# A change to a kernel

A Trainium2 kernel in raw Bass. Each change is traced through the code before it is run; then its result is given, and at the end why.

## The inputs

From the reference program:

~~~python
kernel_name = 'mk_flamingo_gated_d2_seqx_r8_3b70f5'
~~~

The reference program's inputs, by name, type and shape:

~~~text
x: float32 [32, 128, 128]
ctx_1024: float32 [32, 128, 128]
g_xattn: float32 [2]
g_ffn: float32 [2]
L0_xattn_ifgate_w: float32 [16, 384]
L0_xattn_ifgate_b: float32 [16]
L0_xattn_outnorm_w: float32 [128]
L0_ffn_W1: float32 [512, 128]
L0_ffn_b1: float32 [512]
L0_ffn_W2: float32 [128, 512]
L0_ffn_b2: float32 [128]
L1_ffn_gate_weight: float32 [8, 128]
L1_ffn_w1: float32 [8, 512, 128]
L1_ffn_b1: float32 [8, 512]
L1_ffn_w2: float32 [8, 128, 512]
L1_ffn_b2: float32 [8, 128]
~~~

## The kernel

This version passes the check below. Parts that the changes do not touch are left out, as marked.

~~~python
from contextlib import ExitStack
import concourse.bass as bass
import concourse.mybir as mybir
F32 = mybir.dt.float32
BF16 = mybir.dt.bfloat16
I32 = mybir.dt.int32
U32 = mybir.dt.uint32
ALU = mybir.AluOpType
ACT = mybir.ActivationFunctionType
AX = mybir.AxisListType.X
P = 128
B = 32
D = 128
NH, DH = 8, 16
HID = 512
NC = HID // P
E = 8
G4 = B // 4
TOK = B * P
KTH = 4 * 128 * 6
MAGIC = 12582912.0
BIG = 1e30
LN_EPS, NORM_EPS, BACKEND_EPS = 1e-5, 1e-6, 5e-5
GATE_CAP = 15.0
VW = DH + 1
RC = 32
NRC = P // RC
SHIFT = [31] + [29 - 2 * n for n in range(15)] + [0]
ROUNDS = len(SHIFT)
RW = P + 1
def program(nc, x, ctx_, g_x, g_f, if_w, if_b, on_w, a_w1, a_b1, a_w2, a_b2, gate_w, m_w1, m_b1, m_w2, m_b2, out):
    with ExitStack() as stack:
        def sb(name, shape, dt=F32):
            return stack.enter_context(nc.sbuf_tensor(name, shape, dt))
        def sem(name):
            return stack.enter_context(nc.semaphore(name))
        def dram(name, shape, dt):
            return nc.dram_tensor(name, shape, dt)
        xs = sb("xs", [P, B, D])
        cs = sb("cs", [P, B, D])
        xn_w1 = sb("xn_w1", [P, B * D])
        kT_w2 = sb("kT_w2", [P, B * D])
        A = sb("A", [P, 16384])
        Bm = sb("Bm", [P, 14848])
        slab = sb("slab", [P, 2048])
        slab2 = sb("slab2", [P, 512])
        PS = stack.enter_context(nc.psum_tensor("PS", [P, 8, 512], F32))
# ... lines 48 to 146 left out
        eT = sb("eT", [P, 2, B])
        aa_tmp = Bm[:, 10752:14848].rearrange("p (b d) -> p b d", b=B)
        wraw = slab[:, 0:1024].rearrange("p (s c) -> p s c", s=2)
        wcp = slab[:, 1024:2048].rearrange("p (s c) -> p s c", s=2)
        lg = A[:, 15360:15616].rearrange("p (b e) -> p b e", b=B)
        gts = A[:, 15616:15872].rearrange("p (b e) -> p b e", b=B)
        gtT = A[0:32, 15872:16128].rearrange("p (s t) -> p s t", s=2)
        sel = sb("sel", [P, 16])
        seli = sb("seli", [P, 16], U32)
        key, flip, top, step = (seli[:, k:k + 1] for k in range(4))
        cand, digit = seli[:, 4:7], seli[:, 8:11]
        ykept = Bm[:, 0:4096].rearrange("p (e c) -> p e c", e=E)
        gbias = Bm[:, 4096:8192]
        d_dram = dram("d_scratch", (B, P, P), F32).ap()
        r_dram = dram("r_scratch", (B, RW, RW), F32).ap()
        k_dram = dram("k_scratch", (B, P, P), BF16).ap()
        S = {n: sem(n) for n in (
            "pool_step", "dve_step", "act_step",
            "consts_made", "small_in", "b2_in", "small_turned", "small_kept", "tg_in_ready", "tg_ready",
            "csq_done", "bn_done", "ln_sqrt", "ln_done", "q_turned", "c_turned", "q_kept", "k_kept",
            "gates_summed", "gates_biased", "gates_capped", "nlf_ready", "cumsum_done", "a_ready", "a_turned",
            "m_ready", "m_turned", "m_tok_ready", "expnm_ready", "parts_ready", "mblk_ready", "vaug_ready",
# ... lines 169 to 176 left out
            "raw_turned", "raw_kept", "w_split",
            "x4_turned", "x4_kept", "x4_split", "logits_done", "count_ready", "count_all", "gates_ready", "late_added", "bias_added", "gb_kept",
            "gt_turned", "gt_kept", "gb_done", "gb_added", "h_ready", "h_gelu", "h_high", "h_low_even", "h_low_odd", "y_ready",
            "y_added", "stored")}
        x_in = [sem(f"x_in{c}") for c in range(4)]
        ctx_in = [sem(f"ctx_in{c}") for c in range(4)]
        d_in = [sem(f"d_in{c}") for c in range(2)]
        raw_in = [sem(f"raw_in{c}") for c in range(2)]
        def bank(n, a=0, b=512):
            return PS[:, n, a:b]
        def bankb(n):
            return PS[:, n, 0:256].bitcast(BF16)
        def g4(ap, g):
            return ap[:, 4 * g:4 * g + 4]
        def four(ap):
            return ap.rearrange("p (k t) -> p k t", k=4)
        def rep(ap, n):
            return ap.unsqueeze(1).to_broadcast([ap.shape[0], n, ap.shape[1]])
        def heads(m):
            return oall[:, bass.ds(m * 4, 4), :].rearrange("p b (h w) -> p (b h) w", h=NH)
        def last(ap, n):
            return ap.unsqueeze(2).to_broadcast([ap.shape[0], ap.shape[1], n])
        def raw_load(pool, n):
            if n < E:
                dst, src = four(wraw[:, n % 2, :]), m_w1[n].rearrange("(c p) d -> p c d", c=NC)
            else:
                dst, src = wraw[:, n % 2, :], m_w2[n - E]
            pool.dma_start(dst, src).then_inc(raw_in[n % 2], 16)
        def steps_out(sp, c):
            sp.wait_ge(S["k_cut"], c + 1)
            for q in range(4):
                sp.dma_start(k_dram[:, RC * c + 8 * q:RC * c + 8 * q + 8], ch_d[32 * q:32 * q + 32]).then_inc(S["k_out"], 16)
            sp.wait_ge(S["k_out"], 64 * (c + 1))
            sp.dma_start(kb[0:B, RC * c:RC * c + RC], k_dram[:, RC * c:RC * c + RC]).then_inc(S["k_in"], 16)
        def back_steps(dve, link, c):
# ... lines 212 to 215 left out
            dve.tensor_tensor(ch_g, r9[:, 0:8, 0:P], r9[:, 0:8, 1:RW], ALU.is_le)
            dve.tensor_tensor(ch_m, r9[:, 1:9, 0:P], ch_m, ALU.is_ge).then_inc(S["left_ready"], 1)
            dve.wait_ge(S["k_made"], c + 1)
            fl = lambda v: v.rearrange("p r j -> p (r j)")
# ... lines 220 to 226 left out
        def _(sp):
# ... lines 228 to 232 left out
            for c in range(4):
                sp.dma_start(xs[:, 8 * c:8 * c + 8], x[8 * c:8 * c + 8].rearrange("b t d -> t b d")).then_inc(x_in[c], 16)
                sp.dma_start(cs[:, 8 * c:8 * c + 8], ctx_[8 * c:8 * c + 8].rearrange("b t d -> t b d")).then_inc(ctx_in[c], 16)
                if c == 0:
# ... lines 237 to 250 left out
            for c in range(NRC):
                sp.wait_ge(S["row_done"], RC * (c + 1))
                lo = 0 if c == 0 else 1
                sp.dma_start(r_dram[:, RC * c + lo:RC * c + RC + 1], rring[0:B, c % 2, lo:RC + 1]).then_inc(S["r_out"], 16)
                if c + 2 < NRC:
                    sp.dma_start(dring[0:B, c % 2], d_dram[:, RC * (c + 2):RC * (c + 3)]).then_inc(d_in[c % 2], 16)
                sp.wait_ge(S["r_out"], 16 * (c + 1))
                if c >= 1:
                    sp.wait_ge(S["left_ready"], c)
                for q in range(4):
                    rows = r_dram[:, RC * c + 8 * q:RC * c + 8 * q + 9]
                    sp.dma_start(r9[32 * q:32 * q + 32], rows).then_inc(S["r9_in"], 16)
                if c >= 1:
                    steps_out(sp, c - 1)
            steps_out(sp, NRC - 1)
            for blk in range(2):
                sp.wait_ge(S["bias_added"], blk + 1)
                sp.dma_start(out[4 * blk:4 * blk + 4].rearrange("b t d -> t b d"), g4(xs, blk)).then_inc(S["stored"], 16)
            with sp.Fori(2, G4) as blk:
                sp.wait_ge(S["y_added"], blk * E + (E + 2))
                sp.dma_start(out[bass.ds(blk * 4, 4)].rearrange("b t d -> t b d"),
                             xs[:, bass.ds(blk * 4, 4)]).then_inc(S["stored"], 16)
            sp.wait_ge(S["stored"], 16 * G4)
        @block.gpsimd
        def _(pool):
            steps = [0]
            def link(ins):
                steps[0] += 1
                ins.then_inc(S["pool_step"], 1)
                pool.wait_ge(S["pool_step"], steps[0])
# ... lines 281 to 293 left out
            pool.affine_select(out=identb[:], in_=identb[:], compare_op=ALU.not_equal, fill=1.0, base=0, pattern=line, channel_multiplier=-1)
            pool.affine_select(out=tri[:], in_=tri[:], compare_op=ALU.is_ge, fill=0.0, base=0, pattern=line, channel_multiplier=-1)
            pool.affine_select(out=neg[:], in_=neg[:], compare_op=ALU.is_ge, fill=-BIG, base=0, pattern=line, channel_multiplier=-1).then_inc(S["consts_made"], 1)
            for c in range(4):
                pool.wait_ge(ctx_in[c], 16)
# ... lines 299 to 303 left out
            def slot_keys(g, k):
                pool.wait_ge(S["sc_ready"], g * 8 + (2 * k + 2))
                pool.tensor_copy(kslot[:, k % 2, :], kT[:, bass.ds(g * 512 + k * P, P)]).then_inc(S["kslot_ready"], 1)
            def squares(m):
                pool.wait_ge(S["o_kept"], m * 8 + 10)
                o3 = heads(m)[:, :, 0:DH]
                pool.tensor_tensor(osq[:, bass.ds(m * 512, 512)].rearrange("p (m w) -> p m w", w=DH), o3, o3, ALU.mult).then_inc(S["osq_done"], 1)
            def chain(ins, m, i):
                ins.then_inc(S["onto_step"], 1)
                pool.wait_ge(S["onto_step"], m * 3 + i)
            def normed(m):
                pool.wait_ge(S["osum_done"], m + 1)
                t = osq[:, bass.ds(m * 512, 512)]
                f = fin[:, 1, bass.ds(m * 32, 32)]
                chain(pool.tensor_tensor(f, f, mhalf[:], ALU.pow), m, 1)
                chain(pool.tensor_tensor(t.rearrange("p (m w) -> p m w", w=DH), heads(m)[:, :, 0:DH], last(f, DH), ALU.mult), m, 2)
            def onto(m):
                t4 = four(osq[:, bass.ds(m * 512, 512)])
                chain(pool.tensor_tensor(t4, t4, rep(onw_b[:], 4), ALU.mult), m, 3)
                row = xs[:, bass.ds(m * 4, 4), :]
                pool.tensor_tensor(row, row, t4, ALU.add).then_inc(S["x2_ready"], 1)
            for g in range(G4):
                slot_keys(g, 0)
# ... lines 327 to 336 left out
            pool.wait_ge(S["ln_done"], 2 * G4)
            pool.tensor_tensor(xs[:], xs[:], rep(ab2_b[:], B), ALU.add).then_inc(S["b2_added"], 1)
            raw_load(pool, 0)
            raw_load(pool, 1)
            pool.wait_ge(S["dsum_done"], G4)
            for n in range(2 * E):
                wh, wl = (w1h, w1l) if n < E else (w2h, w2l)
                pool.wait_ge(S["raw_kept"], n + 1)
                if n + 2 < 2 * E:
# ... lines 346 to 350 left out
            link(pool.memset(scanmask[:, :, 0:1], 0.0))
            for c in range(NRC):
                pool.wait_ge(S["left_ready"], c + 1)
                link(pool.tensor_tensor(ch_k, rep(iota2[:], 8), ch_g, ALU.subtract))
                pool.tensor_tensor(ch_k, ch_k, ch_m, ALU.mult).then_inc(S["k_made"], 1)
            def low(blk, e, c):
                pool.wait_ge(S["h_high"], blk * (E * NC) + (e * NC + c + 1))
                pool.tensor_tensor(hl[:, e % 2, c, :], hf[:, c, :], hh[:, e % 2, c, :], ALU.subtract)\
                    .then_inc(S["h_low_even" if c % 2 == 0 else "h_low_odd"], 1)
            for e in range(E):
                for c in range(NC):
                    low(0, e, c)
            with pool.Fori(1, G4) as blk:
                for e in range(E):
                    for c in range(0, NC, 2):
                        low(blk, e, c)
        @block.scalar
        def _(act):
            steps = [0]
            def link(ins):
                steps[0] += 1
                ins.then_inc(S["act_step"], 1)
                act.wait_ge(S["act_step"], steps[0])
            def ln(n):
                for h in range(2):
                    act.wait_ge(S["bn_done"], 2 * n + h + 1)
                    act.activation(lnt[:, 5, 16 * h:16 * h + 16], lnt[:, 4, 16 * h:16 * h + 16], ACT.Sqrt, bias=cst[:, 0:1]).then_inc(S["ln_sqrt"], 1)
            act.sem_inc(S["exp_done"], 2)
            act.sem_inc(S["o_kept"], 2)
            act.sem_inc(S["h_gelu"], 4)
            act.wait_ge(S["tg_in_ready"], 1)
            act.activation(tg[:], tgr[:], ACT.Tanh).then_inc(S["tg_ready"], 1)
# ... lines 383 to 386 left out
            for g in range(G4):
                act.wait_ge(S["c_turned"], g + 1)
                act.activation(kT[:, 512 * g:512 * g + 512], bank(2 + g % 2), ACT.Copy).then_inc(S["k_kept"], 1)
            act.wait_ge(S["gates_biased"], 1)
            act.activation(pre, pre, ACT.Tanh, scale=1.0 / GATE_CAP).then_inc(S["gates_capped"], 1)
# ... lines 392 to 399 left out
            with act.Fori(0, G4) as g:
                def keep(m):
                    act.wait_ge(S["av_done"], g * 8 + (m + 3))
                    o = 2 * VW * (m % 2)
                    own = PS[:, 6 + m % 2, o:o + 4 * 7 * VW].rearrange("p (j w) -> p j w", j=4)[:, :, 0:VW]
                    act.activation(oall[:, bass.ds(g * 4 + m // 2, 1), 4 * VW * (m % 2):4 * VW * (m % 2) + 4 * VW]
                                   .rearrange("p b (j w) -> p (b j) w", j=4), own, ACT.Copy).then_inc(S["o_kept"], 1)
                for k in range(4):
                    for half in range(2):
# ... lines 409 to 424 left out
            for n in range(2):
                act.wait_ge(S["wq_turned"], n + 1)
                dst = w1q if n == 0 else w2q.rearrange("p c d -> p (c d)")
                act.activation(dst, bankb(5 + n), ACT.Copy).then_inc(S["wq_kept"], 1)
            for nb in range(G4):
                act.wait_ge(S["xq_turned"], nb + 1)
                act.activation(xqT[:, 512 * nb:512 * nb + 512], bankb(nb % 2), ACT.Copy).then_inc(S["xqT_kept"], 1)
                for c in range(NC):
                    act.wait_ge(S["ffn1_done"], NC * nb + c + 1)
# ... lines 434 to 440 left out
            for g in range(G4 + 1):
                if g < G4:
                    act.wait_ge(S["x3T_turned"], g + 1)
                    if g >= 2:
                        act.wait_ge(S["dsum_done"], g - 1)
                    act.activation(xT2[:, g % 2, :], bank(g % 2), ACT.Copy, scale=-2.0)
                    act.activation(xTsq[:, g % 2, :], bank(g % 2), ACT.Square).then_inc(S["x3T_kept"], 1)
                if g >= 1:
                    act.wait_ge(S["dsq_ready"], g)
                    act.activation(g4(dist, g - 1), g4(dsq, g - 1), ACT.Sqrt).then_inc(S["dist_ready"], 1)
            for n in range(2 * E):
                if n >= 2:
                    act.wait_ge(S["w_split"], n - 1)
                act.wait_ge(S["raw_turned"], n + 1)
                act.activation(wcp[:, n % 2, :], bank(4 + n % 2), ACT.Copy).then_inc(S["raw_kept"], 1)
            ln(3)
            for g in range(G4):
                act.wait_ge(S["x4_turned"], g + 1)
                if g >= 2:
                    act.wait_ge(S["logits_done"], g - 1)
                    act.wait_ge(S["x4_split"], g - 1)
                act.activation(x4f[:, g % 2, :], bank(g % 2), ACT.Copy).then_inc(S["x4_kept"], 1)
            def gelu(blk, e):
                for c in range(NC):
                    act.wait_ge(S["h_ready"], blk * (E * NC) + (e * NC + c + 1))
                    act.wait_ge(S["h_low_even" if c % 2 == 0 else "h_low_odd"], blk * (2 * E) + (2 * e + c // 2 + 1))
                    b1 = small_t[:, 48 + e * NC + c:49 + e * NC + c]
                    act.activation(hf[:, c, :], bank(c), ACT.Gelu_apprx_tanh, bias=b1).then_inc(S["h_gelu"], 1)
            def keep_y(e):
                act.wait_ge(S["y_ready"], e + 3)
                act.activation(ykept[:, e, :], bank(4 + e % 2), ACT.Copy).then_inc(S["y_added"], 1)
            gelu(0, 0)
            for e in range(1, E):
                gelu(0, e)
                keep_y(e - 1)
            gelu(1, 0)
            keep_y(E - 1)
            for e in range(1, E + 2):
                if e - 1 < G4:
                    act.wait_ge(S["gt_turned"], e)
                    act.activation(gtT[:, (e - 1) % 2, :], PS[0:32, 6, 0:P], ACT.Copy).then_inc(S["gt_kept"], 1)
                if e >= 2:
                    act.wait_ge(S["gb_done"], e - 1)
                    act.activation(gbias[:, 512 * (e - 2):512 * (e - 1)], bank(7), ACT.Copy).then_inc(S["gb_kept"], 1)
                if e < E:
                    gelu(1, e)
            with act.Fori(2, G4) as blk:
                for e in range(E):
                    gelu(blk, e)
        @block.vector
        def _(dve):
            steps = [0]
            def link(ins):
                steps[0] += 1
                ins.then_inc(S["dve_step"], 1)
                dve.wait_ge(S["dve_step"], steps[0])
            def ts(out, a, s1, s2, op0, op1=ALU.bypass):
                return dve.tensor_scalar(out, a, s1, s2, op0, op1)
            def ln_stats(n, h):
                w = slice(16 * h, 16 * h + 16)
                t = lambda k: lnt[:, k, w]
                dve.tensor_tensor(t(0), bns[:, w, 1], bns[:, w, 4], ALU.add)
                dve.tensor_tensor(t(1), bns[:, w, 1], bns[:, w, 4], ALU.subtract)
                link(dve.tensor_tensor(t(2), bns[:, w, 2], bns[:, w, 5], ALU.add))
                ts(t(3), t(0), 0.5, None, ALU.mult)
                link(dve.tensor_tensor(t(6), t(1), t(1), ALU.mult))
                link(ts(t(6), t(6), 0.25, None, ALU.mult))
                dve.scalar_tensor_tensor(out=t(4), in0=t(2), scalar=1.0 / D, in1=t(6), op0=ALU.mult, op1=ALU.add).then_inc(S["bn_done"], 1)
            def ln_scales(n, h):
                w = slice(16 * h, 16 * h + 16)
                dve.wait_ge(S["ln_sqrt"], 2 * n + h + 1)
                link(dve.reciprocal(lnt[:, 7, w], lnt[:, 5, w]))
            def ln_apply(h, src, dst):
                for b in range(16 * h, 16 * h + 16):
                    ins = ts(dst[:, b, :], src[:, b, :], lnt[:, 3, b:b + 1], lnt[:, 7, b:b + 1], ALU.subtract, ALU.mult)
                    if b % 4 == 3:
                        ins.then_inc(S["ln_done"], 1)
            def ln(n, src, dst, src_ready=None):
                for h in range(2):
                    for b in range(16 * h, 16 * h + 16):
                        if src_ready is not None:
                            src_ready(b)
                        ins = dve.bn_stats(bns[:, b, :], src[:, b, :])
                    link(ins)
                    ln_stats(n, h)
                for h in range(2):
                    ln_scales(n, h)
                    ln_apply(h, src, dst)
            def spread(n):
                dve.wait_ge(S["mm_turned"], n + 1)
                link(dve.tensor_reduce(gq[0:2, 0:1], PS[0:2, 7, 0:P], AX, ALU.max))
                ts(gq[0:2, 2:4], identf[0:2, 0:2], gq[0:2, 0:1], None, ALU.mult).then_inc(S["mm_global"], 1)
                dve.wait_ge(S["mm_spread"], n + 1)
                link(dve.tensor_copy(mm[:, 2:4], bank(7, P, P + 2)))
            def affine(o):
                q = lambda k: qs[:, o + k:o + k + 1]
                link(dve.tensor_tensor(q(0), mm[:, 2:3], mm[:, 3:4], ALU.add))
                link(ts(q(1), q(0), 1.0 / 255.0, 1e-8, ALU.mult, ALU.max))
                link(dve.reciprocal(q(0), q(1)))
                link(ts(q(2), q(0), mm[:, 3:4], MAGIC, ALU.mult, ALU.add))
                link(ts(q(2), q(2), MAGIC, -128.0, ALU.subtract, ALU.add))
                link(ts(q(2), q(2), -128.0, 127.0, ALU.max, ALU.min))
                ts(q(3), q(2), -1.0, MAGIC + 127.0, ALU.mult, ALU.add)
                link(ts(q(2), q(2), -1.0, MAGIC - 128.0, ALU.mult, ALU.add))
            dve.sem_inc(S["prod_done"], 2)
            dve.sem_inc(S["y_added"], 2)
            dve.sem_inc(S["h_low_odd"], 2)
# ... lines 548 to 572 left out
            def x_here(b):
                if b % 8 == 0:
                    dve.wait_ge(x_in[b // 8], 16)
# ... lines 576 to 597 left out
            arep = A[:, 12288:13312].rearrange("p (b r h) -> p b r h", b=B, r=4)
            dve.tensor_copy(arep, a_tok.unsqueeze(2).to_broadcast([P, B, 4, NH])).then_inc(S["a_ready"], 1)
            for j in range(2):
                dve.wait_ge(S["a_turned"], j + 1)
# ... lines 602 to 622 left out
            def weights_of(g, k, half):
                u = g * 8 + (2 * k + half)
                dve.wait_ge(S["exp_done"], u + 3)
                dve.wait_ge(S["sc_ready"], u + 5)
                dve.wait_ge(S["av_done"], u + 1)
                dve.tensor_tensor(smat[:, half, :].rearrange("p (j c) -> p j c", j=2),
                                  decay[:, half, :].rearrange("p (j c) -> p j c", j=2),
                                  PS[:, 2 + 2 * half:4 + 2 * half, 0:256], ALU.mult).then_inc(S["prod_done"], 1)
            def slot_queries(g, k):
                dve.wait_ge(S["sc_ready"], g * 8 + (2 * k + 2))
                for r in range(2):
                    ins = ts(qslot[:, k % 2, r], qT[:, bass.ds(g * 512 + k * P, P)], pm[:, r:r + 1], None, ALU.mult)
                ins.then_inc(S["qslot_ready"], 1)
            def divisors(m):
                f = lambda k: fin[:, k, bass.ds(m * 32, 32)]
                dve.wait_ge(S["o_kept"], m * 8 + 10)
                s3 = heads(m)[:, :, DH:VW]
                chain(dve.scalar_tensor_tensor(out=f(0).unsqueeze(2), in0=s3, scalar=-1.0, in1=s3, op0=ALU.mult, op1=ALU.max), m, 1)
                chain(dve.scalar_tensor_tensor(out=f(0), in0=f(0), scalar=4 * BACKEND_EPS,
                                              in1=expnm[:].rearrange("p b h -> p (b h)")[:, bass.ds(m * 32, 32)],
                                              op0=ALU.add, op1=ALU.max), m, 2)
                dve.scalar_tensor_tensor(out=f(2), in0=f(0), scalar=NORM_EPS, in1=f(0), op0=ALU.mult, op1=ALU.mult)
            def mean_squares(m):
                f = lambda k: fin[:, k, bass.ds(m * 32, 32)]
                dve.wait_ge(S["osq_done"], m + 1)
                chain(dve.tensor_reduce(f(1), osq[:, bass.ds(m * 512, 512)].rearrange("p (m w) -> p m w", w=DH), AX, ALU.add), m, 3)
                dve.scalar_tensor_tensor(out=f(1), in0=f(1), scalar=1.0 / DH, in1=f(2), op0=ALU.mult, op1=ALU.add).then_inc(S["osum_done"], 1)
            def x_stats(m):
                dve.wait_ge(S["x2_ready"], m + 1)
                for k in range(4):
                    dve.bn_stats(bns[:].rearrange("p b s -> p (b s)")[:, bass.ds(m * 24 + 6 * k, 6)],
                                 xs[:].rearrange("p b d -> p (b d)")[:, bass.ds(m * 512 + P * k, P)])
            def x_range(m, w):
                op = ALU.max if w == 0 else ALU.min
                return dve.tensor_reduce(hmm[:, w, bass.ds(m * 4, 4)], xs[:, bass.ds(m * 4, 4), :], AX, op)
            def chain(ins, m, i):
                ins.then_inc(S["norm_step"], 1)
                dve.wait_ge(S["norm_step"], m * 3 + i)
# ... lines 661 to 665 left out
            def group(g, norm=True, stats=True, more=True):
# ... lines 667 to 678 left out
                if not norm:
                    dve.wait_ge(S["w_scaled"], 1)
                    link(ts(wtmp, wtmp, MAGIC - 127.0, MAGIC + 127.0, ALU.max, ALU.min))
                    ts(wqb, wtmp, MAGIC, None, ALU.subtract).then_inc(S["wq_ready"], 1)
                weights_of(g, 2, 0)
                slot_queries(g, 3)
# ... lines 685 to 713 left out
            link(dve.tensor_tensor(four(t), four(t), rep(onw_b[:], 4), ALU.mult))
            dve.tensor_tensor(g4(xs, m), g4(xs, m), four(t), ALU.add).then_inc(S["x2_ready"], 1)
            ln_stats(1, 0)
            x_stats(m)
# ... lines 718 to 731 left out
            link(dve.tensor_tensor(qs[:, 12:13], qs[:, affine_x + 1:affine_x + 2], qs[:, 0:1], ALU.mult))
            dve.tensor_tensor(ab2_b[:], ab2_b[:], tg[:, 2:3].to_broadcast([P, D]), ALU.mult).then_inc(S["scale_ready"], 1)
            dve.wait_ge(S["wq_turned"], 2)
            ln_apply(1, xs, xn)
            for c in range(4):
                v = xn_w1[:, 1024 * c:1024 * c + 1024]
                dve.wait_ge(S["x_scaled"], c + 1)
                link(ts(v, v, qs[:, affine_x + 2:affine_x + 3], qs[:, affine_x + 3:affine_x + 4], ALU.max, ALU.min))
                ts(xq[:, 1024 * c:1024 * c + 1024], v, MAGIC, None, ALU.subtract).then_inc(S["xq_ready"], 1)
            for nb in range(G4):
                dve.wait_ge(S["gelu_done"], NC * (nb + 1))
# ... lines 743 to 747 left out
            link(dve.tensor_reduce(mm[:, 4:5], hmm[:, 1, :], AX, ALU.min))
            ts(mm[:, 1:2], mm[:, 4:5], -1.0, None, ALU.mult).then_inc(S["mm_ready"], 1)
            spread(2)
            affine_h = 24
# ... lines 752 to 755 left out
            def add2(nb):
                dve.wait_ge(S["ffn2_done"], nb + 1)
                dve.scalar_tensor_tensor(out=g4(xs, nb), in0=four(bank(nb % 2)), scalar=qs[:, 13:14], in1=g4(xs, nb),
                                         op0=ALU.mult, op1=ALU.add).then_inc(S["ffn2_added"], 1)
            dve.wait_ge(S["b2_added"], 1)
            for nb in range(G4):
                v = hid[:, :, 512 * nb:512 * nb + 512]
                dve.wait_ge(S["h_scaled"], nb + 1)
                link(ts(v, v, qs[:, affine_h + 2:affine_h + 3], qs[:, affine_h + 3:affine_h + 4], ALU.max, ALU.min))
                ts(hq[:, :, 512 * nb:512 * nb + 512], v, MAGIC, None, ALU.subtract).then_inc(S["hq_ready"], 1)
                if nb >= 1:
                    add2(nb - 1)
# ... lines 768 to 793 left out
            for i in reversed(range(P)):
                if i % RC == RC - 1:
                    dve.wait_ge(S["k_in"], 16 * NRC)
                dve.scalar_tensor_tensor(out=rowm[:], in0=iota2[0:B], scalar=ee[:, i + 1:i + 2], in1=kb[0:B, i, :],
                                         op0=ALU.is_le, op1=ALU.mult, accum_out=ee[:, i:i + 1]).then_inc(S["track_done"], 1)
                dve.wait_ge(S["track_done"], P - i)
            dve.wait_ge(S["e_turned"], 1)
            link(dve.tensor_copy(eT[:], bank(0, 0, 2 * B).rearrange("p (w b) -> p w b", w=2)))
            for g in range(G4):
                for b in range(4 * g, 4 * g + 4):
                    ins = ts(pathm[:, b, :], iota2[:], eT[:, 1, b:b + 1], None, ALU.is_le)
                link(ins)
                for b in range(4 * g, 4 * g + 4):
                    ins = dve.scalar_tensor_tensor(out=path[:, b, :], in0=iota2[:], scalar=eT[:, 0, b:b + 1], in1=pathm[:, b, :],
                                                   op0=ALU.is_ge, op1=ALU.mult)
                ins.then_inc(S["path_ready"], 1)
            for g in range(G4):
                dve.wait_ge(S["expanded"], g + 1)
                dve.scalar_tensor_tensor(out=g4(xs, g), in0=four(bank(1 + g % 2)), scalar=tg[:, 1:2], in1=g4(xs, g),
                                         op0=ALU.mult, op1=ALU.add).then_inc(S["expanded_added"], 1)
            dve.wait_ge(S["expanded_added"], G4)
            ln(3, xs, x4)
            for g in range(G4):
                dve.wait_ge(S["x4_kept"], g + 1)
                w = slice(512 * g, 512 * g + 512)
                link(dve.tensor_copy(x4h[:, w], x4f[:, g % 2, :]))
                dve.tensor_tensor(x4l[:, w], x4f[:, g % 2, :], x4h[:, w], ALU.subtract).then_inc(S["x4_split"], 1)
            dve.wait_ge(S["logits_done"], G4)
            lgf = lg.rearrange("p b e -> p (b e)")
            link(dve.tensor_copy(lgf, bank(2, 0, B * E)))
            dve.memset(key, 0)
            dve.memset(flip, 0xFFFFFFFF)
            dve.memset(top, 1 << 31)
            for k in range(3):
                dve.memset(digit[:, k:k + 1], k + 1)
            link(dve.memset(cand, 0))
            def count(k):
                return dve.tensor_scalar(selw[:, k, :], lgf, cand[:, k:k + 1].bitcast(F32), None, ALU.is_lt, ALU.add, accum_out=sel[:, k:k + 1])
            def round_start(n):
                if n == 0:
                    count(0).then_inc(S["count_ready"], 1)
                    return
                w = 1 if n == ROUNDS - 1 else 3
                link(dve.scalar_tensor_tensor(out=cand[:, 0:w], in0=digit[:, 0:w], scalar=SHIFT[n], in1=key.to_broadcast([P, w]),
                                              op0=ALU.logical_shift_left, op1=ALU.bitwise_or))
                link(dve.tensor_tensor(cand[:, 0:w], cand[:, 0:w], flip.to_broadcast([P, w]), ALU.bitwise_xor))
                for k in range(w):
                    ins = count(k)
                ins.then_inc(S["count_ready"], 1)
            def round_end(n):
                dve.wait_ge(S["count_all"], n + 1)
                if n == 0:
                    link(ts(sel[:, 4:5], bank(7, 0, 1), KTH - 1.0, None, ALU.is_le))
                    dve.copy_predicated(key, sel[:, 4:5].bitcast(U32), top)
                    link(dve.copy_predicated(flip, sel[:, 4:5].bitcast(U32), top))
                    return
                w = 1 if n == ROUNDS - 1 else 3
                link(dve.tensor_scalar(sel[:, 8:8 + w], bank(7, 0, w), KTH - 1.0, None, ALU.is_le, ALU.add, accum_out=sel[:, 4:5]))
                link(ts(step, sel[:, 4:5], float(1 << SHIFT[n]), None, ALU.mult))
                link(dve.tensor_tensor(key, key, step, ALU.bitwise_or))
            def gates():
                link(dve.tensor_tensor(cand[:, 0:1], key, flip, ALU.bitwise_xor))
                link(dve.scalar_tensor_tensor(out=gts, in0=lg, scalar=cand[:, 0:1].bitcast(F32), in1=lg, op0=ALU.is_ge, op1=ALU.mult))
                ts(gts, gts, tg[:, 3:4], None, ALU.mult).then_inc(S["gates_ready"], 1)
            def parts(blk, e):
                for c in range(NC):
                    dve.wait_ge(S["h_gelu"], blk * (E * NC) + (e * NC + c + 5))
                    if c == 0:
                        dve.wait_ge(S["y_ready"], blk * E + (e + 1))
                    dve.tensor_copy(hh[:, e % 2, c, :], hf[:, c, :]).then_inc(S["h_high"], 1)
                    if isinstance(blk, int) and blk == 0:
                        m = e * NC + c
                        if m % 2:
                            round_end(m // 2)
                            round_start(m // 2 + 1)
                    if not (isinstance(blk, int) and blk == 0) and c % 2:
                        dve.wait_ge(S["h_high"], blk * (E * NC) + (e * NC + c + 1))
                        dve.tensor_tensor(hl[:, e % 2, c, :], hf[:, c, :], hh[:, e % 2, c, :], ALU.subtract).then_inc(S["h_low_odd"], 1)
            def gated_sum(blk, e):
                dve.wait_ge(S["y_ready"], blk * E + (e + 3))
                dve.wait_ge(S["y_added"], blk * E + (e + 2))
                for k in range(4):
                    row = xs[:].rearrange("p b d -> p (b d)")[:, bass.ds(blk * 512 + k * P, P)]
                    gate = gts.rearrange("p b e -> p (b e)")[:, bass.ds(blk * (4 * E) + (k * E + e), 1)]
                    ins = dve.scalar_tensor_tensor(out=row, in0=bank(4 + e % 2, P * k, P * k + P), scalar=gate, in1=row,
                                                   op0=ALU.mult, op1=ALU.add)
                ins.then_inc(S["y_added"], 1)
            def late_sum(e):
                for k in range(4):
                    if e:
                        dve.wait_ge(S["late_added"], 4 * (e - 1) + k + 1)
                    dve.scalar_tensor_tensor(out=xs[:, k, :], in0=ykept[:, e, P * k:P * k + P], scalar=gts[:, k, e:e + 1], in1=xs[:, k, :],
                                             op0=ALU.mult, op1=ALU.add).then_inc(S["late_added"], 1)
            def bias_sum(blk):
                rows = slice(512 * blk, 512 * blk + 512) if isinstance(blk, int) else bass.ds(blk * 512, 512)
                row = xs[:].rearrange("p b d -> p (b d)")[:, rows]
                return dve.tensor_tensor(row, row, gbias[:, rows], ALU.add)
            round_start(0)
            for e in range(E):
                parts(0, e)
            round_end(ROUNDS - 1)
            gates()
            dve.wait_ge(S["gates_ready"], 1)
            dve.wait_ge(S["y_added"], E + 2)
            parts(1, 0)
            for e in range(1, E):
                late_sum(e - 1)
                parts(1, e)
                gated_sum(1, e - 1)
            late_sum(E - 1)
            parts(2, 0)
            gated_sum(1, E - 1)
            dve.wait_ge(S["gb_kept"], G4)
            dve.wait_ge(S["late_added"], 4 * E)
            dve.wait_ge(S["y_added"], 2 * E + 2)
            bias_sum(0).then_inc(S["bias_added"], 1)
            bias_sum(1).then_inc(S["bias_added"], 1)
            with dve.Fori(2, G4 - 1) as blk:
                bias_sum(blk).then_inc(S["bias_added"], 1)
                dve.wait_ge(S["bias_added"], blk + 1)
                for e in range(1, E):
                    parts(blk, e)
                    gated_sum(blk, e - 1)
                parts(blk + 1, 0)
                gated_sum(blk, E - 1)
            bias_sum(G4 - 1).then_inc(S["bias_added"], 1)
            dve.wait_ge(S["bias_added"], G4)
            for e in range(1, E):
                parts(G4 - 1, e)
                gated_sum(G4 - 1, e - 1)
            gated_sum(G4 - 1, E - 1)
        @block.tensor
        def _(pe):
            def spread(n):
                pe.wait_ge(S["mm_ready"], n + 1)
                pe.transpose(PS[0:2, 7, 0:P], mm[:, 0:2], identf[:]).then_inc(S["mm_turned"], 1)
                pe.wait_ge(S["mm_global"], n + 1)
                pe.matmul(bank(7, P, P + 2), ones[0:2, :], gq[0:2, 2:4], start=True, stop=True).then_inc(S["mm_spread"], 1)
            pe.sem_inc(S["sc_ready"], 4)
            pe.sem_inc(S["av_done"], 2)
            pe.sem_inc(S["y_ready"], 2)
            pe.wait_ge(S["consts_made"], 1)
            pe.wait_ge(S["small_in"], 16 * 9)
# ... lines 937 to 982 left out
                def weigh(k, half):
                    u = g * 8 + (2 * k + half)
                    pe.wait_ge(S["prod_done"], u + 3)
                    pe.wait_ge(S["o_kept"], u + 1)
                    for j in range(4):
                        v6 = vaug[:, bass.ds(g * 4 + k, 1), 2 * VW * half:2 * VW * half + 6 * VW].rearrange("p b w -> p (b w)")
                        ins = pe.matmul(bank(6 + half, 6 * VW * j, 6 * VW * (j + 1)), smat[:, half, P * j:P * j + P], v6, start=True, stop=True)
                    ins.then_inc(S["av_done"], 1)
# ... lines 991 to 1098 left out
            pe.wait_ge(S["x4_split"], G4)
            pe.wait_ge(S["w_split"], 2 * E)
            def hidden(blk, e):
                xw = slice(512 * blk, 512 * blk + 512) if isinstance(blk, int) else bass.ds(blk * 512, 512)
                for c in range(NC):
                    pe.wait_ge(S["h_gelu"], blk * (E * NC) + (e * NC + c + 1))
                    pe.matmul(bank(c), w1h[:, e, c, :], x4h[:, xw], start=True, stop=False)
                    pe.matmul(bank(c), w1h[:, e, c, :], x4l[:, xw], start=False, stop=False)
                    pe.matmul(bank(c), w1l[:, e, c, :], x4h[:, xw], start=False, stop=True).then_inc(S["h_ready"], 1)
                    if isinstance(blk, int) and blk == 0 and c % 2 == 1:
                        counts(2 * e + c // 2)
            def outputs(blk, e):
                pe.wait_ge(S["y_added"], blk * E + (e + 1))
                for c in range(NC):
                    pe.wait_ge(S["h_low_even" if c % 2 == 0 else "h_low_odd"], blk * (2 * E) + (2 * e + c // 2 + 3))
                    for k in range(4):
                        o = bank(4 + e % 2, P * k, P * k + P)
                        t = slice(P * k, P * k + P)
                        pe.matmul(o, hh[:, e % 2, c, t], w2h[:, e, c, :], start=(c == 0 and k == 0), stop=False, skip_group_check=True)
                        pe.matmul(o, hh[:, e % 2, c, t], w2l[:, e, c, :], start=False, stop=False, skip_group_check=True)
                        ins = pe.matmul(o, hl[:, e % 2, c, t], w2h[:, e, c, :], start=False, stop=(c == NC - 1), skip_group_check=True)
                ins.then_inc(S["y_ready"], 1)
            def counts(n):
                w = 1 if n in (0, ROUNDS - 1) else 3
                pe.wait_ge(S["count_ready"], n + 1)
                pe.matmul(bank(7, 0, w), ones[:], sel[:, 0:w], start=True, stop=True).then_inc(S["count_all"], 1)
            def gated_bias(e):
                if e - 1 < G4:
                    if e >= 2:
                        pe.wait_ge(S["gt_kept"], e - 1)
                    pe.transpose(PS[0:32, 6, 0:P], gts[:, 4 * e - 4:4 * e, :].rearrange("p b e -> p (b e)"), identf[:]).then_inc(S["gt_turned"], 1)
                if e >= 2:
                    if e >= 3:
                        pe.wait_ge(S["gb_kept"], e - 2)
                    pe.matmul(bank(7), gtT[:, (e - 2) % 2, :], b2blk[:].rearrange("p k d -> p (k d)"), start=True, stop=True).then_inc(S["gb_done"], 1)
            hidden(0, 0)
            for e in range(1, E):
                hidden(0, e)
                outputs(0, e - 1)
            counts(ROUNDS - 1)
            hidden(1, 0)
            outputs(0, E - 1)
            pe.wait_ge(S["gates_ready"], 1)
            pe.wait_ge(S["b2_in"], 64)
            for e in range(1, E + 2):
                gated_bias(e)
                if e < E:
                    hidden(1, e)
                    outputs(1, e - 1)
            hidden(2, 0)
            outputs(1, E - 1)
            with pe.Fori(2, G4 - 1) as blk:
                for e in range(1, E):
                    hidden(blk, e)
                    outputs(blk, e - 1)
                hidden(blk + 1, 0)
                outputs(blk, E - 1)
            for e in range(1, E):
                hidden(G4 - 1, e)
                outputs(G4 - 1, e - 1)
            outputs(G4 - 1, E - 1)
_INS = ['x', 'ctx_1024', 'g_xattn', 'g_ffn', 'L0_xattn_ifgate_w', 'L0_xattn_ifgate_b', 'L0_xattn_outnorm_w', 'L0_ffn_W1',
        'L0_ffn_b1', 'L0_ffn_W2', 'L0_ffn_b2', 'L1_ffn_gate_weight', 'L1_ffn_w1', 'L1_ffn_b1', 'L1_ffn_w2', 'L1_ffn_b2']
_OUTS = [((32, 128, 128), 'float32')]
def kernel(**inputs):
    import numpy as _np
    import concourse.bacc as _bacc
    from concourse import mybir as _mybir
    from concourse.bass_utils import run_bass_kernel_spmd as _run
    nc = _bacc.Bacc("TRN2", target_bir_lowering=False, num_devices=1)
    arrays, args = {}, []
    for name in _INS:
        a = _np.ascontiguousarray(inputs[name])
        arrays[f"in_{name}_dram"] = a
        args.append(nc.dram_tensor(f"in_{name}_dram", a.shape, _mybir.dt.from_np(a.dtype), kind="ExternalInput").ap())
    for i, (shape, dtype) in enumerate(_OUTS):
        dt = _mybir.dt.from_np(_np.dtype(dtype))
        args.append(nc.dram_tensor(f"out_{i}_dram", shape, dt, kind="ExternalOutput").ap())
    program(nc, *args)
    r = _run(nc, [arrays], core_ids=[0])
    got = tuple(r.results[0][f"out_{i}_dram"] for i in range(len(_OUTS)))
    return got[0]
~~~

## The check

Each version is built for the chip and then run in the instruction-level simulator with its race detector on. The run must end, and the outputs must be finite and agree with the reference within bounds. A version can fail by a data race, a semaphore race, a deadlock, NaN or inf, wrong values, a read of memory that it has not written, or a refusal by the build. The simulator fills memory that was never written with NaN and refuses most reads of bytes that still belong to an earlier tile.

## Change 1, to the kernel above

~~~diff
--- before.py
+++ after.py
@@ -27,6 +27,7 @@
 NRC = P // RC
 SHIFT = [31] + [29 - 2 * n for n in range(15)] + [0]
 ROUNDS = len(SHIFT)
+NS = 2
 RW = P + 1
 def program(nc, x, ctx_, g_x, g_f, if_w, if_b, on_w, a_w1, a_b1, a_w2, a_b2, gate_w, m_w1, m_b1, m_w2, m_b2, out):
     with ExitStack() as stack:
@@ -153,10 +154,10 @@
         gtT = A[0:32, 15872:16128].rearrange("p (s t) -> p s t", s=2)
         sel = sb("sel", [P, 16])
         seli = sb("seli", [P, 16], U32)
-        key, flip, top, step = (seli[:, k:k + 1] for k in range(4))
+        key, ones32, step = (seli[:, k:k + 1] for k in range(3))
         cand, digit = seli[:, 4:7], seli[:, 8:11]
-        ykept = Bm[:, 0:4096].rearrange("p (e c) -> p e c", e=E)
-        gbias = Bm[:, 4096:8192]
+        ykept = Bm[:, 0:NS * 4096]
+        gbias = Bm[:, NS * 4096:(NS + 1) * 4096]
         d_dram = dram("d_scratch", (B, P, P), F32).ap()
         r_dram = dram("r_scratch", (B, RW, RW), F32).ap()
         k_dram = dram("k_scratch", (B, P, P), BF16).ap()
@@ -263,10 +264,10 @@
                 if c >= 1:
                     steps_out(sp, c - 1)
             steps_out(sp, NRC - 1)
-            for blk in range(2):
+            for blk in range(2 * NS):
                 sp.wait_ge(S["bias_added"], blk + 1)
                 sp.dma_start(out[4 * blk:4 * blk + 4].rearrange("b t d -> t b d"), g4(xs, blk)).then_inc(S["stored"], 16)
-            with sp.Fori(2, G4) as blk:
+            with sp.Fori(2 * NS, G4) as blk:
                 sp.wait_ge(S["y_added"], blk * E + (E + 2))
                 sp.dma_start(out[bass.ds(blk * 4, 4)].rearrange("b t d -> t b d"),
                              xs[:, bass.ds(blk * 4, 4)]).then_inc(S["stored"], 16)
@@ -357,10 +358,11 @@
                 pool.wait_ge(S["h_high"], blk * (E * NC) + (e * NC + c + 1))
                 pool.tensor_tensor(hl[:, e % 2, c, :], hf[:, c, :], hh[:, e % 2, c, :], ALU.subtract)\
                     .then_inc(S["h_low_even" if c % 2 == 0 else "h_low_odd"], 1)
-            for e in range(E):
-                for c in range(NC):
-                    low(0, e, c)
-            with pool.Fori(1, G4) as blk:
+            with pool.Fori(0, NS) as blk:
+                for e in range(E):
+                    for c in range(NC):
+                        low(blk, e, c)
+            with pool.Fori(NS, G4) as blk:
                 for e in range(E):
                     for c in range(0, NC, 2):
                         low(blk, e, c)
@@ -466,15 +468,16 @@
                     act.wait_ge(S["h_low_even" if c % 2 == 0 else "h_low_odd"], blk * (2 * E) + (2 * e + c // 2 + 1))
                     b1 = small_t[:, 48 + e * NC + c:49 + e * NC + c]
                     act.activation(hf[:, c, :], bank(c), ACT.Gelu_apprx_tanh, bias=b1).then_inc(S["h_gelu"], 1)
-            def keep_y(e):
-                act.wait_ge(S["y_ready"], e + 3)
-                act.activation(ykept[:, e, :], bank(4 + e % 2), ACT.Copy).then_inc(S["y_added"], 1)
+            def keep_y(blk, e):
+                act.wait_ge(S["y_ready"], blk * E + (e + 3))
+                act.activation(ykept[:, bass.ds(blk * (512 * E) + e * 512, 512)], bank(4 + e % 2), ACT.Copy).then_inc(S["y_added"], 1)
             gelu(0, 0)
-            for e in range(1, E):
-                gelu(0, e)
-                keep_y(e - 1)
-            gelu(1, 0)
-            keep_y(E - 1)
+            with act.Fori(0, NS) as blk:
+                for e in range(1, E):
+                    gelu(blk, e)
+                    keep_y(blk, e - 1)
+                gelu(blk + 1, 0)
+                keep_y(blk, E - 1)
             for e in range(1, E + 2):
                 if e - 1 < G4:
                     act.wait_ge(S["gt_turned"], e)
@@ -483,8 +486,8 @@
                     act.wait_ge(S["gb_done"], e - 1)
                     act.activation(gbias[:, 512 * (e - 2):512 * (e - 1)], bank(7), ACT.Copy).then_inc(S["gb_kept"], 1)
                 if e < E:
-                    gelu(1, e)
-            with act.Fori(2, G4) as blk:
+                    gelu(NS, e)
+            with act.Fori(NS + 1, G4) as blk:
                 for e in range(E):
                     gelu(blk, e)
         @block.vector
@@ -822,53 +825,46 @@
             lgf = lg.rearrange("p b e -> p (b e)")
             link(dve.tensor_copy(lgf, bank(2, 0, B * E)))
             dve.memset(key, 0)
-            dve.memset(flip, 0xFFFFFFFF)
-            dve.memset(top, 1 << 31)
+            dve.memset(ones32, 0xFFFFFFFF)
             for k in range(3):
                 dve.memset(digit[:, k:k + 1], k + 1)
             link(dve.memset(cand, 0))
             def count(k):
                 return dve.tensor_scalar(selw[:, k, :], lgf, cand[:, k:k + 1].bitcast(F32), None, ALU.is_lt, ALU.add, accum_out=sel[:, k:k + 1])
             def round_start(n):
-                if n == 0:
-                    count(0).then_inc(S["count_ready"], 1)
-                    return
-                w = 1 if n == ROUNDS - 1 else 3
-                link(dve.scalar_tensor_tensor(out=cand[:, 0:w], in0=digit[:, 0:w], scalar=SHIFT[n], in1=key.to_broadcast([P, w]),
-                                              op0=ALU.logical_shift_left, op1=ALU.bitwise_or))
-                link(dve.tensor_tensor(cand[:, 0:w], cand[:, 0:w], flip.to_broadcast([P, w]), ALU.bitwise_xor))
+                w = 3 if 0 < n < ROUNDS - 1 else 1
+                if n:
+                    link(dve.scalar_tensor_tensor(out=cand[:, 0:w], in0=digit[:, 0:w], scalar=SHIFT[n], in1=key.to_broadcast([P, w]),
+                                                  op0=ALU.logical_shift_left, op1=ALU.bitwise_xor))
                 for k in range(w):
                     ins = count(k)
                 ins.then_inc(S["count_ready"], 1)
             def round_end(n):
                 dve.wait_ge(S["count_all"], n + 1)
                 if n == 0:
-                    link(ts(sel[:, 4:5], bank(7, 0, 1), KTH - 1.0, None, ALU.is_le))
-                    dve.copy_predicated(key, sel[:, 4:5].bitcast(U32), top)
-                    link(dve.copy_predicated(flip, sel[:, 4:5].bitcast(U32), top))
+                    link(ts(sel[:, 4:5], bank(7, 0, 1), KTH - 1.0, None, ALU.is_gt))
+                    link(dve.copy_predicated(key, sel[:, 4:5].bitcast(U32), ones32))
                     return
                 w = 1 if n == ROUNDS - 1 else 3
                 link(dve.tensor_scalar(sel[:, 8:8 + w], bank(7, 0, w), KTH - 1.0, None, ALU.is_le, ALU.add, accum_out=sel[:, 4:5]))
                 link(ts(step, sel[:, 4:5], float(1 << SHIFT[n]), None, ALU.mult))
-                link(dve.tensor_tensor(key, key, step, ALU.bitwise_or))
+                link(dve.tensor_tensor(key, key, step, ALU.bitwise_xor))
             def gates():
-                link(dve.tensor_tensor(cand[:, 0:1], key, flip, ALU.bitwise_xor))
-                link(dve.scalar_tensor_tensor(out=gts, in0=lg, scalar=cand[:, 0:1].bitcast(F32), in1=lg, op0=ALU.is_ge, op1=ALU.mult))
+                link(dve.scalar_tensor_tensor(out=gts, in0=lg, scalar=key.bitcast(F32), in1=lg, op0=ALU.is_ge, op1=ALU.mult))
                 ts(gts, gts, tg[:, 3:4], None, ALU.mult).then_inc(S["gates_ready"], 1)
             def parts(blk, e):
+                search = isinstance(blk, int) and blk < NS
                 for c in range(NC):
                     dve.wait_ge(S["h_gelu"], blk * (E * NC) + (e * NC + c + 5))
                     if c == 0:
                         dve.wait_ge(S["y_ready"], blk * E + (e + 1))
                     dve.tensor_copy(hh[:, e % 2, c, :], hf[:, c, :]).then_inc(S["h_high"], 1)
-                    if isinstance(blk, int) and blk == 0:
-                        m = e * NC + c
-                        if m % 2:
-                            round_end(m // 2)
-                            round_start(m // 2 + 1)
-                    if not (isinstance(blk, int) and blk == 0) and c % 2:
+                    if not search and c % 2:
                         dve.wait_ge(S["h_high"], blk * (E * NC) + (e * NC + c + 1))
                         dve.tensor_tensor(hl[:, e % 2, c, :], hf[:, c, :], hh[:, e % 2, c, :], ALU.subtract).then_inc(S["h_low_odd"], 1)
+                if search:
+                    round_end(blk * E + e)
+                    round_start(blk * E + e + 1)
             def gated_sum(blk, e):
                 dve.wait_ge(S["y_ready"], blk * E + (e + 3))
                 dve.wait_ge(S["y_added"], blk * E + (e + 2))
@@ -878,37 +874,41 @@
                     ins = dve.scalar_tensor_tensor(out=row, in0=bank(4 + e % 2, P * k, P * k + P), scalar=gate, in1=row,
                                                    op0=ALU.mult, op1=ALU.add)
                 ins.then_inc(S["y_added"], 1)
-            def late_sum(e):
+            def late_sum(blk, e):
                 for k in range(4):
                     if e:
-                        dve.wait_ge(S["late_added"], 4 * (e - 1) + k + 1)
-                    dve.scalar_tensor_tensor(out=xs[:, k, :], in0=ykept[:, e, P * k:P * k + P], scalar=gts[:, k, e:e + 1], in1=xs[:, k, :],
+                        dve.wait_ge(S["late_added"], blk * (4 * E) + (4 * (e - 1) + k + 1 - 4 * E * NS))
+                    row = xs[:].rearrange("p b d -> p (b d)")[:, bass.ds(blk * 512 + (k * P - 512 * NS), P)]
+                    gate = gts.rearrange("p b e -> p (b e)")[:, bass.ds(blk * (4 * E) + (k * E + e - 4 * E * NS), 1)]
+                    kept = ykept[:, bass.ds(blk * (512 * E) + (e * 512 + k * P - 512 * E * NS), P)]
+                    dve.scalar_tensor_tensor(out=row, in0=kept, scalar=gate, in1=row,
                                              op0=ALU.mult, op1=ALU.add).then_inc(S["late_added"], 1)
             def bias_sum(blk):
                 rows = slice(512 * blk, 512 * blk + 512) if isinstance(blk, int) else bass.ds(blk * 512, 512)
                 row = xs[:].rearrange("p b d -> p (b d)")[:, rows]
                 return dve.tensor_tensor(row, row, gbias[:, rows], ALU.add)
             round_start(0)
-            for e in range(E):
-                parts(0, e)
+            for blk in range(NS):
+                for e in range(E):
+                    parts(blk, e)
+            parts(NS, 0)
             round_end(ROUNDS - 1)
             gates()
             dve.wait_ge(S["gates_ready"], 1)
-            dve.wait_ge(S["y_added"], E + 2)
-            parts(1, 0)
-            for e in range(1, E):
-                late_sum(e - 1)
-                parts(1, e)
-                gated_sum(1, e - 1)
-            late_sum(E - 1)
-            parts(2, 0)
-            gated_sum(1, E - 1)
+            with dve.Fori(NS, 2 * NS) as blk:
+                for e in range(1, E):
+                    late_sum(blk, e - 1)
+                    parts(blk, e)
+                    gated_sum(blk, e - 1)
+                late_sum(blk, E - 1)
+                parts(blk + 1, 0)
+                gated_sum(blk, E - 1)
             dve.wait_ge(S["gb_kept"], G4)
-            dve.wait_ge(S["late_added"], 4 * E)
-            dve.wait_ge(S["y_added"], 2 * E + 2)
-            bias_sum(0).then_inc(S["bias_added"], 1)
-            bias_sum(1).then_inc(S["bias_added"], 1)
-            with dve.Fori(2, G4 - 1) as blk:
+            dve.wait_ge(S["late_added"], 4 * E * NS)
+            dve.wait_ge(S["y_added"], 2 * NS * E + 2)
+            for blk in range(2 * NS):
+                bias_sum(blk).then_inc(S["bias_added"], 1)
+            with dve.Fori(2 * NS, G4 - 1) as blk:
                 bias_sum(blk).then_inc(S["bias_added"], 1)
                 dve.wait_ge(S["bias_added"], blk + 1)
                 for e in range(1, E):
@@ -1105,8 +1105,8 @@
                     pe.matmul(bank(c), w1h[:, e, c, :], x4h[:, xw], start=True, stop=False)
                     pe.matmul(bank(c), w1h[:, e, c, :], x4l[:, xw], start=False, stop=False)
                     pe.matmul(bank(c), w1l[:, e, c, :], x4h[:, xw], start=False, stop=True).then_inc(S["h_ready"], 1)
-                    if isinstance(blk, int) and blk == 0 and c % 2 == 1:
-                        counts(2 * e + c // 2)
+                    if isinstance(blk, int) and c == 1 and blk * E + e < ROUNDS:
+                        counts(blk * E + e)
             def outputs(blk, e):
                 pe.wait_ge(S["y_added"], blk * E + (e + 1))
                 for c in range(NC):
@@ -1132,22 +1132,22 @@
                         pe.wait_ge(S["gb_kept"], e - 2)
                     pe.matmul(bank(7), gtT[:, (e - 2) % 2, :], b2blk[:].rearrange("p k d -> p (k d)"), start=True, stop=True).then_inc(S["gb_done"], 1)
             hidden(0, 0)
-            for e in range(1, E):
-                hidden(0, e)
-                outputs(0, e - 1)
-            counts(ROUNDS - 1)
-            hidden(1, 0)
-            outputs(0, E - 1)
+            for blk in range(NS):
+                for e in range(1, E):
+                    hidden(blk, e)
+                    outputs(blk, e - 1)
+                hidden(blk + 1, 0)
+                outputs(blk, E - 1)
             pe.wait_ge(S["gates_ready"], 1)
             pe.wait_ge(S["b2_in"], 64)
             for e in range(1, E + 2):
                 gated_bias(e)
                 if e < E:
-                    hidden(1, e)
-                    outputs(1, e - 1)
-            hidden(2, 0)
-            outputs(1, E - 1)
-            with pe.Fori(2, G4 - 1) as blk:
+                    hidden(NS, e)
+                    outputs(NS, e - 1)
+            hidden(NS + 1, 0)
+            outputs(NS, E - 1)
+            with pe.Fori(NS + 1, G4 - 1) as blk:
                 for e in range(1, E):
                     hidden(blk, e)
                     outputs(blk, e - 1)
~~~

### Trace

1. The hunks in order.
- `NS = 2` is added.
- `seli` now holds `key, ones32, step`. `ykept` becomes `Bm[:, 0:8192]` and `gbias` becomes `Bm[:, 8192:12288]`.
- SP stores blocks 0..3 on `bias_added` and 4..7 on `y_added`.
- Pool runs all chunks for blocks 0..1 and even chunks for 2..7.
- ACT runs `keep_y(blk, e)` in a loop over blocks 0..1, then mixes bias copies with `gelu(2, e)`, then loops over 3..7.
- DVE search: xor form, no `flip` or `top`, one round per expert. `search = blk < NS`.
- DVE `late_sum(blk, e)` has offsets shifted back by NS blocks. The loop covers blocks 2..3, with four bias sums, then a loop from 4. The wait `y_added >= E + 2` is gone.
- PE: `counts(blk * E + e)` after c == 1, two static blocks, bias work in block 2, loop from 3.

2. Search arithmetic. The old form for a non-negative threshold had key = flip = 1<<31, so `cand` was the digits alone; the negative form had key = 0 and flip all ones, so `cand` was the complement. The new one: `ALU.is_gt` sets key to all ones only when the count of `lg < 0` exceeds KTH-1, otherwise key stays 0. Then `digit << SHIFT[n]` xor key gives the same two patterns. The untested bits of key are all equal to its sign, so `key ^= step` replaces the old or. `gates` reads `key.bitcast(F32)`, which equals the old key^flip. Same candidates in every round.

3. Is the new operand form legal? `op0=logical_shift_left, op1=bitwise_xor` on U32 views is an all-bit-vector pair like the old shift and or; the Trainium skill's page on DVE scalar operands states that AND/OR/XOR and logical shifts are exact on raw bits. `ones32` is memset before the linked `memset(cand, 0)`; its first read is in `round_end(0)`, behind the linked `ts` into `sel[:, 4:5]`. `step` is written by `ts` before its read. No unwritten word.

4. Round numbering. ROUNDS = 17. DVE: `round_start(0)`; `parts(0, e)` ends round e and starts e+1; `parts(0, 7)` starts 8; `parts(1, 7)` ends 15 and starts 16; after `parts(2, 0)` comes `round_end(16)`. PE: `hidden(0, 0..7)` makes counts 0..7, `hidden(1, 0..7)` 8..15, `hidden(2, 0)` 16. `hidden(2, 1)` gives 17, not < 17; `hidden(3, 0)` gives 24. Each count is made once.

5. Can counts and parts wait on each other? `hidden(0, 1)` at c = 1 waits `count_ready >= 2`, given after `parts(0, 0)`. That needs `h_gelu >= 8`, i.e. all four chunks of `hidden(0, 0)`, already issued, and `round_end(0)` needs counts(0), also issued. Middle: `hidden(1, 0)` waits `count_ready >= 9`, after `parts(0, 7)`, which needs `y_ready >= 8` = 2 + outputs(0, 0..5), before it on PE. Last: counts(16) needs `parts(1, 7)`, which needs `y_ready >= 16` = 2 + 14, through outputs(1, 5), also earlier. No cycle.

6. `sel` and bank 7. `round_start(n+1)` rewrites `sel` after `count_all >= n+1`. counts(n+1) rewrites bank 7 after `count_ready >= n+2`, behind the linked read in `round_end(n)`. `gated_bias` uses bank 7 after `gates_ready`, behind `round_end(16)`. Ordered.

7. ACT and `y_ready`. keep_y(0, 0) waits 3 = 2+1. keep_y(1, 0) waits 11 = 2+9. keep_y(1, 7) waits 18 = 2+16; outputs(1, 7) stands before PE's `gates_ready` wait. outputs(1, 6) waits `y_added >= 15` = 2 + 13, keep_y through (1, 4), which follows gelu(1, 5). `gates_ready` needs `parts(2, 0)`: `h_gelu >= 72` and `y_ready >= 17` (outputs(1, 6)), both issued. No hang.

8. Low parts. Blocks 0 and 1: Pool writes all chunks and DVE none, since `search` is true. From block 2 `parts` writes the odd ones, static `parts(2, 0)` included, and Pool the even ones. outputs(2, 0) waits `h_low_odd >= 35` = 2 + 32 + 1, met by `parts(2, 0)` c = 1. gelu(1, 0) waits even >= 17 = 2 + 15, i.e. low(0, 7) c = 0. No Pool and DVE increments of `h_low_odd` overlap: `parts(2, 0)` c = 1 needs `h_gelu >= 70`, and gelu(2, 0) c = 1 waited odd >= 33; c = 3 waits 34, all 32 Pool increments. But DVE's c = 1 increment could come when the count is 33, and so meet that 34 before Pool's last one. Is this a semaphore race?

9. Test of step 8. Pool's 32nd odd increment is low(1, 7, 3). DVE c = 1 of `parts(2, 0)` waits `y_ready >= 17` at c = 0, which covers low(1, 6) only, and then `h_gelu >= 70`. But gelu c = 2 on ACT stands after c = 1. gelu(2, 0) c = 1 waits odd >= 2*16 + 0 + 0 + 1 = 33 = 2 + 31, so low(1, 7, 1) only. Does anything else order low(1, 7, 3) before DVE c = 1? Pool's order: low(1, 7, 2) then (1, 7, 3), then low(2, 0, 0), which increments the even semaphore. DVE's c = 1 waits only `h_high >= blk*32 + 2` = 66, its own. So on counts alone DVE's increment could stand in for Pool's. The printed old code had the same shape at its 0/1 boundary: Pool's low(0, 7, 3) against DVE `parts(1, 0)`. There, however, `dve.wait_ge(S["y_added"], E + 2)` stood before `parts(1, 0)`: 10 = 2 + 8 keep_y, the last of which needs outputs(0, 7), which waits every low of (0, 7). The old wait ordered Pool's last odd increment before DVE's first.

10. Is that wait replaced? Before `parts(2, 0)` DVE now has `parts(1, 7)`, with `y_ready >= 16`, and `round_end(15)`, `round_start(16)`. `count_all >= 16` comes from hidden(1, 7) at c = 1. `y_ready >= 17` is outputs(1, 6), with low(1, 6). None covers low(1, 7, 3). The matching wait at 18 first stands in `gated_sum(2, 0)`, too late. So ACT's wait for 34 before gelu(2, 0) c = 3, which guards `hf` chunk 3 against low(1, 7, 3), can be met by DVE's increment; so can PE's wait for 34 in outputs(1, 7) c = 2..3, which guards `hl[:, 1, 3]`. The increments come from two engines with no order between them.

11. Does a slow Pool make it real? DVE c = 1 needs gelu(2, 0) c = 1 done (which needs low(1, 7, 1)), while Pool has low(1, 7, 2) and (1, 7, 3) to do. The skill's GPSIMD page measures a two-input fp32 op at about twice the DVE's time, so Pool may lag. Nothing orders it in any case.

12. Remaining places. Late sums: `late_sum(2, 0)` waits for nothing itself, but `y_ready >= 17` carries PE's `y_added >= 15`, past keep_y(0, 7) = 10. Block 3 stands behind `gated_sum(2, 0)` with 18. `late_added`: blk = 3, e = 1, k = 0 waits 33. Before the bias sums: 64 and 34 = 2 + 16 + 16. SP blk 4 waits 42 = 34 + 8. `bias_sum(4)` is waited before its sums. All agree.

13. Space: 12288 of 14848 columns of `Bm`. Other tenants of `Bm` lie in left-out lines, so nothing is concluded.

14. Weighing. Values and counts hold, and the search is equal. The one fault found is the dropped `y_added >= E + 2` wait, which also separated Pool's and DVE's increments of `h_low_odd`; a wait for 34 can now be met by either. The check's detector should report this as a semaphore race, ahead of any data race on `hf` or `hl` that would follow from it.

Verdict before the run: it fails with a semaphore race (chance of passing: 14 in 100).

### Result

The version failed with a semaphore race.

~~~text
SemaphoreRace: Activation (I-1373) waits for semaphore $209 h_low_odd >= 34, which can be met by Pool (I-595) (incremented it to 34) and also by DVE (I-4115) (incremented it to 35): on hardware the wait may pass after either.
~~~

## Trying a fix

Step 10 found it: Activation's `h_low_odd >= 34` is `gelu(2, 0)` at `c == 3`, Pool's increment is `low(1, 7, 3)`, DVE's comes from `parts(NS, 0)`. The dropped `y_added` wait must return, counted for both kept blocks, before that call.

~~~diff
--- before.py
+++ after.py
@@ -892,4 +892,5 @@
                 for e in range(E):
                     parts(blk, e)
+            dve.wait_ge(S["y_added"], NS * E + 2)
             parts(NS, 0)
             round_end(ROUNDS - 1)
~~~

Count 18 needs `keep_y(1, 7)`, hence `outputs(1, 7)`, which waits for all Pool's odd increments; DVE's increments then follow. No cycle: `counts(16)` needs only `round_start(16)`, already issued, and `gelu(2, 0)` needs only Pool's low parts and `hidden(2, 0)`. The remaining risk is a fault hidden behind the first, chiefly `gbias` in columns 8192 to 12288 of `Bm`, whose other tenants are left out. Passing is likely. Chance of passing: 84 in 100.

The patched version passed the check.

The run confirms that order and the counts; no chip ran it. The patch cures the race, with more order than needed: block 2's first `parts` call now also waits for `keep_y(1, 7)`. "must return" is too strong: a wait on `h_low_odd` itself before DVE's first increment would do. "needs only Pool's low parts and `hidden(2, 0)`" omits `keep_y(1, 6)`, earlier on ACT. The forecast says that the other tenants of `Bm` are left out; `aa_tmp`, in columns 10752 to 14848, is printed and overlaps the new `gbias` by 1536 columns. Only its uses are left out, so the forecast rested on left-out lines for their order.

## Why change 1 failed

For a wait for at least a count, an increment that the wait does not count and that could stand in for one that it counts must be ordered after the wait or after the increments that it counts. DVE's first increment was ordered after neither, and the Trainium skill's architecture page says that engines run in parallel and synchronize only through semaphores. Before the change, `dve.wait_ge(S["y_added"], E + 2)` protected the handover. A chip could let ACT overwrite `hf` chunk 3 while Pool reads it, or PE read `hl[:, 1, 3]` too early (not run).

The trace in hindsight. The trace's forecast was right. Steps 9 and 10 decided it. Three statements are false. Step 8 says "No Pool and DVE increments of `h_low_odd` overlap"; they can, as steps 9 and 10 then correct. Step 10 places PE's wait for 34 at "c = 2..3"; on `h_low_odd` it is c = 3 only, since c = 2 waits on `h_low_even`. The message settles the ACT wait; it does not name PE's. Step 11's claim about Pool lag was not run. Step 13 says that other tenants of `Bm` lie in left-out lines, but `aa_tmp` is printed and shares columns 10752 to 12288 with the new `gbias`; the patched version leaves that overlap as it is and passed.

To carry over. When a change moves the point where a second engine starts incrementing a shared semaphore, or drops a wait before it, take each wait that does not count the second engine's increment. Check that the increment is ordered after that wait or after the increments that the wait counts, and list which removed wait gave that order.
